# Half-tile loads and stores, and a new interleaving of transposes with Gram products in the pairwise-interaction kernel

A Trainium2 kernel in raw Bass, reviewed for correctness before it was run.

## The reference

~~~python
import numpy as np
import jax
import jax.numpy as jnp
def _softmax(x, axis=-1):
    return jax.nn.softmax(x, axis=axis)
def _gelu(x):
    return jax.nn.gelu(x, approximate=True)
def _silu(x):
    return jax.nn.silu(x)
def _sigmoid(x):
    return jax.nn.sigmoid(x)
def _layernorm(x, axis=-1, eps=1e-05):
    m = jnp.mean(x, axis=axis, keepdims=True)
    v = jnp.var(x, axis=axis, keepdims=True)
    return (x - m) / jnp.sqrt(v + eps)
def _scatter_add(tgt, idx, src, axis=0):
    return tgt.at[idx].add(src)
def _segment_sum(src, seg, n):
    return jax.ops.segment_sum(src, seg, n)
kernel_name = 'mk_rec_standalone_d1_rec_r8_b642ab'
def setup_inputs(seed: int=0):
    np.random.seed(seed)
    _w = jnp.asarray
    def _rec_inputs():
        import jax
        import jax.numpy as jnp
        _rk = jax.random.key(seed)
        r_embeddings = 8.78143e-05 + 1.00007 * jax.random.normal(jax.random.fold_in(_rk, 1), (2048, 27, 128), jnp.float32)
        return r_embeddings
    r_embeddings = _rec_inputs()
    def _L0_rec_setup():
        import jax, jax.numpy as jnp
        import numpy as np
        NUM_FEATURES = 27
        FEATURE_DIM = 128
        BATCH = 2048
        _TRIU_I, _TRIU_J = np.triu_indices(NUM_FEATURES, k=1)
        key = jax.random.key(seed)
        embeddings = jax.random.normal(key, (BATCH, NUM_FEATURES, FEATURE_DIM), dtype=jnp.float32)
        return {'embeddings': embeddings}
    _L0_rec_all = _L0_rec_setup()
    _L0_rec_in = {k: v for k, v in _L0_rec_all.items() if k in ()}
    del _L0_rec_all
    return {'r_embeddings': r_embeddings}
def reference(r_embeddings):
    import jax
    import jax.numpy as jnp
    def _L0_rec_ref(embeddings):
        import jax, jax.numpy as jnp
        import numpy as np
        NUM_FEATURES = 27
        FEATURE_DIM = 128
        BATCH = 2048
        _TRIU_I, _TRIU_J = np.triu_indices(NUM_FEATURES, k=1)
        B = embeddings.shape[0]
        interactions = jnp.einsum('bfd,bgd->bfg', embeddings, embeddings)
        flat_interactions = interactions[:, _TRIU_I, _TRIU_J]
        flat_embeddings = embeddings.reshape(B, -1)
        return jnp.concatenate([flat_embeddings, flat_interactions], axis=1)
    y = _L0_rec_ref(r_embeddings)
    return y
_drawn_inputs = setup_inputs
def setup_inputs(seed=0):
    import zlib
    import numpy as np
    out = dict(_drawn_inputs(seed))
    spreads = {}
    factors = {}
    for name, (base, spread) in spreads.items():
        noise = np.random.default_rng([zlib.crc32(name.encode()), seed]).standard_normal(out[name].shape)
        drawn = base * np.exp(spread * noise) if base else spread * noise
        out[name] = jnp.asarray(drawn.astype(out[name].dtype))
    for name, factor in factors.items():
        out[name] = (out[name] * factor).astype(out[name].dtype)
    return out
~~~

## The kernel before

This version passed the check below.

~~~python
from contextlib import ExitStack
import concourse.bass as bass
from concourse import mybir
F32 = mybir.dt.float32
ALU = mybir.AluOpType
P = 128
GROUP = 4
TILES_PER_SUPER = 4
BANK = 512
def build(nc, x, out):
    batches, feats, dim = x.shape
    assert dim == P and GROUP * feats <= P and batches % (P * TILES_PER_SUPER) == 0
    flat = feats * dim
    n_pairs = feats * (feats - 1) // 2
    firsts = feats - 1
    cols = GROUP * firsts
    used = GROUP * feats - 1
    supers = batches // (P * TILES_PER_SUPER)
    assert supers >= 2
    groups = P // GROUP
    units = 4
    gram_unit = groups // units
    assert gram_unit * P == 2 * BANK
    tr_cut = [(feats * u + units - 1) // units for u in range(units + 1)]
    turn_cut = [(firsts * u + units - 1) // units for u in range(units + 1)]
    pair_at = [f * firsts - f * (f - 1) // 2 for f in range(feats)]
    fills = TILES_PER_SUPER * units + units
    with ExitStack() as ctx:
        def sb(name, shape):
            return ctx.enter_context(nc.sbuf_tensor(name, shape, F32))
        def sem(name):
            return ctx.enter_context(nc.semaphore(name))
        ident = sb("ident", [P, P])
        tile_x = [sb(f"tile_x{s}", [P, feats, dim]) for s in range(TILES_PER_SUPER)]
        xT = [sb(f"xT{s}", [P, P, feats]) for s in range(2)]
        gram = sb("gram", [used, TILES_PER_SUPER * groups, firsts])
        pairs = sb("pairs", [P, GROUP, n_pairs])
        tr_ps = [ctx.enter_context(nc.psum_tensor(f"tr_ps{s}", [P, 2, BANK // P, P], F32)) for s in range(2)]
        gram_ps = [ctx.enter_context(nc.psum_tensor(f"gram_ps{s}", [P, gram_unit, P], F32)) for s in range(2)]
        ident_zero = sem("ident_zero")
        consts_ready = sem("consts_ready")
        first_chunk = [sem(f"first_chunk{u}") for u in range(units)]
        x_loaded = [sem(f"x_loaded{s}") for s in range(TILES_PER_SUPER)]
        x_stored = [sem(f"x_stored{s}") for s in range(TILES_PER_SUPER)]
        tr_filled = sem("tr_filled")
        tr_copied = [sem(f"tr_copied{s}") for s in range(2)]
        gram_filled = sem("gram_filled")
        gram_copied = [sem(f"gram_copied{s}") for s in range(2)]
        block_copied = [sem(f"block_copied{n}") for n in range(2)]
        pairs_stored = sem("pairs_stored")
        last_pairs_stored = sem("last_pairs_stored")
        pairs_free = sem("pairs_free")
        def rows(ap, tile):
            return ap[bass.ds(tile * P, P)]
        def halves(u):
            f0, f1 = tr_cut[u], tr_cut[u + 1]
            mid = f0 + (f1 - f0) // 2
            return (f0, mid), (mid, f1)
        def tr_fill(i, pos):
            return pos % 2, fills // 2 * i + pos // 2
        def turn_pos(final):
            return TILES_PER_SUPER * units if final else fills + 1
        def wait_pairs(eng, i, final):
            for u in (units - 2, units - 1):
                slot, uses = tr_fill(i, turn_pos(final) + u)
                eng.wait_ge(tr_copied[slot], 2 * (uses + 1))
        def pair_rows(i):
            dst = out[bass.ds(i * (P * TILES_PER_SUPER), P * TILES_PER_SUPER)]
            return dst.rearrange("(t b) n -> t b n", b=GROUP)[:, :, flat:flat + n_pairs]
        block = ctx.enter_context(nc.Block())
        @block.sync
        def _(sp):
            def load(tile, slot):
                sp.dma_start(tile_x[slot][:], rows(x, tile)).then_inc(x_loaded[slot], 16)
            def store(tile, slot):
                dst = rows(out, tile)[:, 0:flat].rearrange("p (f d) -> p f d", f=feats)
                sp.dma_start(dst, tile_x[slot][:]).then_inc(x_stored[slot], 16)
            for u in range(units):
                f0, f1 = tr_cut[u], tr_cut[u + 1]
                sp.dma_start(tile_x[0][:, f0:f1, :], x[0:P, f0:f1, :]).then_inc(first_chunk[u], 16)
            for s in range(1, TILES_PER_SUPER):
                load(s, s)
            for u in range(units):
                sp.wait_ge(first_chunk[u], 16)
            store(0, 0)
            with sp.Fori(0, supers - 1) as i:
                for m in range(1, TILES_PER_SUPER + 1):
                    slot, before = m % TILES_PER_SUPER, m - 1
                    sp.wait_ge(x_loaded[slot], 16 * i + 16)
                    store(4 * i + m, slot)
                    sp.wait_ge(tr_filled, fills * i + 4 * before + 4)
                    sp.wait_ge(x_stored[before], 16 * i + 16)
                    load(4 * i + m + 3, before)
            for m in range(1, TILES_PER_SUPER):
                sp.wait_ge(x_loaded[m], 16 * supers)
                store(4 * (supers - 1) + m, m)
            wait_pairs(sp, supers - 1, True)
            sp.dma_start(pair_rows(supers - 1), pairs[:]).then_inc(last_pairs_stored, 16)
            sp.wait_ge(last_pairs_stored, 16)
            for s in range(TILES_PER_SUPER):
                sp.wait_ge(x_stored[s], 16 * supers)
        @block.gpsimd
        def _(pool):
            nc.gpsimd.memset(ident[:], 0.0).then_inc(ident_zero, 1)
            pool.wait_ge(ident_zero, 1)
            nc.gpsimd.affine_select(out=ident[:], in_=ident[:], compare_op=ALU.not_equal, fill=1.0, base=0,
                                    pattern=[[-1, P]], channel_multiplier=1).then_inc(consts_ready, 1)
            pool.sem_inc(pairs_free, 1)
            with pool.Fori(0, supers - 1) as i:
                wait_pairs(pool, i, False)
                pool.dma_start(pair_rows(i), pairs[:]).then_inc(pairs_stored, 16)
                pool.wait_ge(pairs_stored, 16 * i + 16)
                pool.sem_inc(pairs_free, 1)
        @block.tensor
        def _(pe):
            def transpose_unit(i, m, u):
                slot, uses = tr_fill(i, 4 * m + u)
                s = m % TILES_PER_SUPER
                pe.wait_ge(tr_copied[slot], 2 * uses)
                for half, (f0, f1) in enumerate(halves(u)):
                    for f in range(f0, f1):
                        last = nc.tensor.transpose(tr_ps[slot][:, half, f - f0, :], tile_x[s][:, f, :], ident[:])
                last.then_inc(tr_filled, 1)
            def gram_products(i, m, u):
                slot = u % 2
                pe.wait_ge(gram_copied[slot], 2 * (4 * i + m) + u // 2)
                src = xT[m % 2]
                for q in range(gram_unit):
                    b0 = (u * gram_unit + q) * GROUP
                    four = src[:, b0:b0 + GROUP, :]
                    rows_of_four = four.rearrange("p b f -> p (b f)")[:, 1:GROUP * feats]
                    last = nc.tensor.matmul(gram_ps[slot][0:used, q, 0:cols], rows_of_four,
                                            four[:, :, 0:firsts], start=True, stop=True)
                last.then_inc(gram_filled, 1)
            def wait_xT(i, m):
                for u in (units - 2, units - 1):
                    slot, uses = tr_fill(i, 4 * m + u)
                    pe.wait_ge(tr_copied[slot], 2 * (uses + 1))
            def turn_unit(i, u, final):
                slot, uses = tr_fill(i, turn_pos(final) + u)
                pe.wait_ge(tr_copied[slot], 2 * uses)
                for f in range(turn_cut[u], turn_cut[u + 1]):
                    n = f - turn_cut[u]
                    last = nc.tensor.transpose(tr_ps[slot][:, n // 4, n % 4, 0:used], gram[0:used, :, f],
                                               ident[0:used, 0:used])
                last.then_inc(tr_filled, 1)
            def supertile(i, final):
                for m in range(TILES_PER_SUPER):
                    for u in range(units):
                        if (m, u) >= (0, 2):
                            if u == 0:
                                wait_xT(i, m)
                            gram_products(i, m, u)
                        if (m, u) < (0, 1):
                            continue
                        ahead, v = m + 1 + (u + 1) // units, (u + 1) % units
                        if final and ahead >= TILES_PER_SUPER:
                            continue
                        if v == 0:
                            s = ahead % TILES_PER_SUPER
                            arrived = 16 * (ahead // TILES_PER_SUPER) + (0 if s == 0 else 16)
                            pe.wait_ge(x_loaded[s], 16 * i + arrived)
                        transpose_unit(i, ahead, v)
                if not final:
                    wait_xT(i, TILES_PER_SUPER)
                    gram_products(i, TILES_PER_SUPER, 0)
                for slot in range(2):
                    pe.wait_ge(gram_copied[slot], 2 * TILES_PER_SUPER * (i + 1))
                for u in range(units):
                    turn_unit(i, u, final)
                if not final:
                    transpose_unit(i + 1, 1, 1)
                    gram_products(i, TILES_PER_SUPER, 1)
            pe.wait_ge(consts_ready, 1)
            for u in range(units):
                pe.wait_ge(first_chunk[u], 16)
                transpose_unit(0, 0, u)
            wait_xT(0, 0)
            gram_products(0, 0, 0)
            gram_products(0, 0, 1)
            pe.wait_ge(x_loaded[1], 16)
            transpose_unit(0, 1, 0)
            transpose_unit(0, 1, 1)
            with pe.Fori(0, supers - 1) as i:
                supertile(i, False)
            supertile(supers - 1, True)
        def copy_program(eng, copy, me):
            block_rows = [(b, P // 2 if b * feats >= P // 2 else 0, b * feats + firsts)
                          for b in reversed(range(GROUP))]
            def copy_transposes(i, m, u):
                slot, _ = tr_fill(i, 4 * m + u)
                if u == 0 and not (isinstance(i, int) and 4 * i + m < 2):
                    eng.wait_ge(gram_filled, 16 * i + 4 * m - 4)
                eng.wait_ge(tr_filled, fills * i + 4 * m + u + 1)
                f0, f1 = halves(u)[me]
                copy(xT[m % 2][:, :, f0:f1],
                     tr_ps[slot][:, me, 0:f1 - f0, :].rearrange("p f b -> p b f")).then_inc(tr_copied[slot], 1)
            def copy_blocks(i, m, u):
                slot = u % 2
                if slot != me:
                    return
                eng.wait_ge(gram_filled, 16 * i + 4 * m + u + 1)
                t0 = (m % TILES_PER_SUPER) * groups + u * gram_unit
                before = (GROUP - 1) * (2 * (4 * i + m) + u // 2)
                for n, (b, p0, p1) in enumerate(block_rows):
                    if n:
                        eng.wait_ge(block_copied[me], before + n)
                    copy(gram[p0:p1, t0:t0 + gram_unit, :],
                         gram_ps[slot][p0:p1, :, b * firsts:(b + 1) * firsts]
                         ).then_inc(block_copied[me] if n < GROUP - 1 else gram_copied[slot], 1)
            def copy_turns(i, u, final):
                slot, _ = tr_fill(i, turn_pos(final) + u)
                if u == 0:
                    eng.wait_ge(pairs_free, i + 1)
                eng.wait_ge(tr_filled, fills * i + turn_pos(final) + u + 1)
                mine = [f for f in range(turn_cut[u], turn_cut[u + 1]) if (f - turn_cut[u]) // 4 == me]
                for f in mine:
                    n = f - turn_cut[u]
                    src = tr_ps[slot][:, n // 4, n % 4, 0:GROUP * feats].rearrange("p (b g) -> p b g", b=GROUP)
                    last = copy(pairs[:, :, pair_at[f]:pair_at[f] + firsts - f], src[:, :, f:firsts])
                last.then_inc(tr_copied[slot], 1)
            return copy_transposes, copy_blocks, copy_turns
        def run_copies(eng, copy, me):
            copy_transposes, copy_blocks, copy_turns = copy_program(eng, copy, me)
            def supertile(i, final):
                for m in range(TILES_PER_SUPER):
                    for u in range(units):
                        if (m, u) >= (0, 2):
                            copy_blocks(i, m, u)
                        if (m, u) < (0, 1):
                            continue
                        ahead, v = m + 1 + (u + 1) // units, (u + 1) % units
                        if final and ahead >= TILES_PER_SUPER:
                            continue
                        copy_transposes(i, ahead, v)
                for u in range(units):
                    copy_turns(i, u, final)
                if not final:
                    copy_blocks(i, TILES_PER_SUPER, 0)
                    copy_transposes(i + 1, 1, 1)
                    copy_blocks(i, TILES_PER_SUPER, 1)
            for u in range(units):
                copy_transposes(0, 0, u)
            copy_blocks(0, 0, 0)
            copy_blocks(0, 0, 1)
            copy_transposes(0, 1, 0)
            copy_transposes(0, 1, 1)
            with eng.Fori(0, supers - 1) as i:
                supertile(i, False)
            supertile(supers - 1, True)
        @block.vector
        def _(dve):
            run_copies(dve, nc.vector.tensor_copy, 0)
        @block.scalar
        def _(act):
            run_copies(act, nc.scalar.copy, 1)
def kernel(r_embeddings):
    import numpy as np
    import concourse.bacc as bacc
    from concourse.bass_utils import run_bass_kernel_spmd
    x = np.ascontiguousarray(r_embeddings)
    batches, feats, dim = x.shape
    width = feats * dim + feats * (feats - 1) // 2
    nc = bacc.Bacc("TRN2", target_bir_lowering=False, num_devices=1)
    x_dram = nc.dram_tensor("in_x_dram", x.shape, mybir.dt.from_np(x.dtype), kind="ExternalInput").ap()
    out_dram = nc.dram_tensor("out_dram", (batches, width), F32, kind="ExternalOutput").ap()
    build(nc, x_dram, out_dram)
    result = run_bass_kernel_spmd(nc, [{"in_x_dram": x}], core_ids=[0])
    return result.results[0]["out_dram"]
~~~

## The change

The change splits each tile's load and store at feature 14, with a semaphore pair per slot and half, so that a slot's first half can be refilled while its second half is still being transposed. TensorE now waits only for the half that a transpose unit reads. The transposes of the next tile are spread between the Gram products by `FOLLOW`, and only one of them is pulled ahead of the loop body. The turns therefore move to positions 20 to 23 of each 20-fill period, and the copy engines follow the same order.

~~~diff
--- before.py
+++ after.py
@@ -21,8 +21,10 @@
     units = 4
     gram_unit = groups // units
     assert gram_unit * P == 2 * BANK
     tr_cut = [(feats * u + units - 1) // units for u in range(units + 1)]
+    half_cut = [0, tr_cut[units // 2], feats]
+    FOLLOW = [(0,), (1,), (2, 3), ()]
     turn_cut = [(firsts * u + units - 1) // units for u in range(units + 1)]
     pair_at = [f * firsts - f * (f - 1) // 2 for f in range(feats)]
     fills = TILES_PER_SUPER * units + units
     with ExitStack() as ctx:
@@ -39,10 +41,10 @@
         gram_ps = [ctx.enter_context(nc.psum_tensor(f"gram_ps{s}", [P, gram_unit, P], F32)) for s in range(2)]
         ident_zero = sem("ident_zero")
         consts_ready = sem("consts_ready")
         first_chunk = [sem(f"first_chunk{u}") for u in range(units)]
-        x_loaded = [sem(f"x_loaded{s}") for s in range(TILES_PER_SUPER)]
-        x_stored = [sem(f"x_stored{s}") for s in range(TILES_PER_SUPER)]
+        x_loaded = [[sem(f"x_loaded{s}_{h}") for h in range(2)] for s in range(TILES_PER_SUPER)]
+        x_stored = [[sem(f"x_stored{s}_{h}") for h in range(2)] for s in range(TILES_PER_SUPER)]
         tr_filled = sem("tr_filled")
         tr_copied = [sem(f"tr_copied{s}") for s in range(2)]
         gram_filled = sem("gram_filled")
         gram_copied = [sem(f"gram_copied{s}") for s in range(2)]
@@ -58,9 +60,9 @@
             return (f0, mid), (mid, f1)
         def tr_fill(i, pos):
             return pos % 2, fills // 2 * i + pos // 2
         def turn_pos(final):
-            return TILES_PER_SUPER * units if final else fills + 1
+            return TILES_PER_SUPER * units if final else fills
         def wait_pairs(eng, i, final):
             for u in (units - 2, units - 1):
                 slot, uses = tr_fill(i, turn_pos(final) + u)
                 eng.wait_ge(tr_copied[slot], 2 * (uses + 1))
@@ -69,37 +71,44 @@
             return dst.rearrange("(t b) n -> t b n", b=GROUP)[:, :, flat:flat + n_pairs]
         block = ctx.enter_context(nc.Block())
         @block.sync
         def _(sp):
-            def load(tile, slot):
-                sp.dma_start(tile_x[slot][:], rows(x, tile)).then_inc(x_loaded[slot], 16)
-            def store(tile, slot):
-                dst = rows(out, tile)[:, 0:flat].rearrange("p (f d) -> p f d", f=feats)
-                sp.dma_start(dst, tile_x[slot][:]).then_inc(x_stored[slot], 16)
+            def load(tile, slot, h):
+                f0, f1 = half_cut[h], half_cut[h + 1]
+                sp.dma_start(tile_x[slot][:, f0:f1, :], rows(x, tile)[:, f0:f1, :]).then_inc(x_loaded[slot][h], 16)
+            def store(tile, slot, h):
+                f0, f1 = half_cut[h], half_cut[h + 1]
+                dst = rows(out, tile)[:, f0 * dim:f1 * dim].rearrange("p (f d) -> p f d", f=f1 - f0)
+                sp.dma_start(dst, tile_x[slot][:, f0:f1, :]).then_inc(x_stored[slot][h], 16)
             for u in range(units):
                 f0, f1 = tr_cut[u], tr_cut[u + 1]
                 sp.dma_start(tile_x[0][:, f0:f1, :], x[0:P, f0:f1, :]).then_inc(first_chunk[u], 16)
             for s in range(1, TILES_PER_SUPER):
-                load(s, s)
-            for u in range(units):
-                sp.wait_ge(first_chunk[u], 16)
-            store(0, 0)
+                for h in range(2):
+                    load(s, s, h)
+            for h in range(2):
+                for u in range(2 * h, 2 * h + 2):
+                    sp.wait_ge(first_chunk[u], 16)
+                store(0, 0, h)
             with sp.Fori(0, supers - 1) as i:
                 for m in range(1, TILES_PER_SUPER + 1):
                     slot, before = m % TILES_PER_SUPER, m - 1
-                    sp.wait_ge(x_loaded[slot], 16 * i + 16)
-                    store(4 * i + m, slot)
-                    sp.wait_ge(tr_filled, fills * i + 4 * before + 4)
-                    sp.wait_ge(x_stored[before], 16 * i + 16)
-                    load(4 * i + m + 3, before)
+                    for h in range(2):
+                        sp.wait_ge(tr_filled, fills * i + 4 * before + 2 * h + 2)
+                        sp.wait_ge(x_stored[before][h], 16 * i + 16)
+                        load(4 * i + m + 3, before, h)
+                        sp.wait_ge(x_loaded[slot][h], 16 * i + 16)
+                        store(4 * i + m, slot, h)
             for m in range(1, TILES_PER_SUPER):
-                sp.wait_ge(x_loaded[m], 16 * supers)
-                store(4 * (supers - 1) + m, m)
+                for h in range(2):
+                    sp.wait_ge(x_loaded[m][h], 16 * supers)
+                    store(4 * (supers - 1) + m, m, h)
             wait_pairs(sp, supers - 1, True)
             sp.dma_start(pair_rows(supers - 1), pairs[:]).then_inc(last_pairs_stored, 16)
             sp.wait_ge(last_pairs_stored, 16)
             for s in range(TILES_PER_SUPER):
-                sp.wait_ge(x_stored[s], 16 * supers)
+                for h in range(2):
+                    sp.wait_ge(x_stored[s][h], 16 * supers)
         @block.gpsimd
         def _(pool):
             nc.gpsimd.memset(ident[:], 0.0).then_inc(ident_zero, 1)
             pool.wait_ge(ident_zero, 1)
@@ -115,8 +124,10 @@
         def _(pe):
             def transpose_unit(i, m, u):
                 slot, uses = tr_fill(i, 4 * m + u)
                 s = m % TILES_PER_SUPER
+                if u % 2 == 0 and not (isinstance(i, int) and 4 * i + m == 0):
+                    pe.wait_ge(x_loaded[s][u // 2], 16 * i + 16)
                 pe.wait_ge(tr_copied[slot], 2 * uses)
                 for half, (f0, f1) in enumerate(halves(u)):
                     for f in range(f0, f1):
                         last = nc.tensor.transpose(tr_ps[slot][:, half, f - f0, :], tile_x[s][:, f, :], ident[:])
@@ -143,45 +154,40 @@
                     n = f - turn_cut[u]
                     last = nc.tensor.transpose(tr_ps[slot][:, n // 4, n % 4, 0:used], gram[0:used, :, f],
                                                ident[0:used, 0:used])
                 last.then_inc(tr_filled, 1)
+            def gram_and_ahead(i, m, u, final):
+                if u == 0:
+                    wait_xT(i, m)
+                gram_products(i, m, u)
+                if not (final and m == TILES_PER_SUPER - 1):
+                    for v in FOLLOW[u]:
+                        transpose_unit(i, m + 1, v)
             def supertile(i, final):
-                for m in range(TILES_PER_SUPER):
+                transpose_unit(i, 1, 1)
+                for u in range(2, units):
+                    gram_and_ahead(i, 0, u, final)
+                for m in range(1, TILES_PER_SUPER):
                     for u in range(units):
-                        if (m, u) >= (0, 2):
-                            if u == 0:
-                                wait_xT(i, m)
-                            gram_products(i, m, u)
-                        if (m, u) < (0, 1):
-                            continue
-                        ahead, v = m + 1 + (u + 1) // units, (u + 1) % units
-                        if final and ahead >= TILES_PER_SUPER:
-                            continue
-                        if v == 0:
-                            s = ahead % TILES_PER_SUPER
-                            arrived = 16 * (ahead // TILES_PER_SUPER) + (0 if s == 0 else 16)
-                            pe.wait_ge(x_loaded[s], 16 * i + arrived)
-                        transpose_unit(i, ahead, v)
+                        gram_and_ahead(i, m, u, final)
                 if not final:
                     wait_xT(i, TILES_PER_SUPER)
                     gram_products(i, TILES_PER_SUPER, 0)
                 for slot in range(2):
                     pe.wait_ge(gram_copied[slot], 2 * TILES_PER_SUPER * (i + 1))
                 for u in range(units):
                     turn_unit(i, u, final)
                 if not final:
-                    transpose_unit(i + 1, 1, 1)
+                    transpose_unit(i + 1, 1, 0)
                     gram_products(i, TILES_PER_SUPER, 1)
             pe.wait_ge(consts_ready, 1)
             for u in range(units):
                 pe.wait_ge(first_chunk[u], 16)
                 transpose_unit(0, 0, u)
             wait_xT(0, 0)
             gram_products(0, 0, 0)
+            transpose_unit(0, 1, 0)
             gram_products(0, 0, 1)
-            pe.wait_ge(x_loaded[1], 16)
-            transpose_unit(0, 1, 0)
-            transpose_unit(0, 1, 1)
             with pe.Fori(0, supers - 1) as i:
                 supertile(i, False)
             supertile(supers - 1, True)
         def copy_program(eng, copy, me):
@@ -221,31 +227,31 @@
                 last.then_inc(tr_copied[slot], 1)
             return copy_transposes, copy_blocks, copy_turns
         def run_copies(eng, copy, me):
             copy_transposes, copy_blocks, copy_turns = copy_program(eng, copy, me)
+            def blocks_and_ahead(i, m, u, final):
+                copy_blocks(i, m, u)
+                if not (final and m == TILES_PER_SUPER - 1):
+                    for v in FOLLOW[u]:
+                        copy_transposes(i, m + 1, v)
             def supertile(i, final):
-                for m in range(TILES_PER_SUPER):
+                copy_transposes(i, 1, 1)
+                for u in range(2, units):
+                    blocks_and_ahead(i, 0, u, final)
+                for m in range(1, TILES_PER_SUPER):
                     for u in range(units):
-                        if (m, u) >= (0, 2):
-                            copy_blocks(i, m, u)
-                        if (m, u) < (0, 1):
-                            continue
-                        ahead, v = m + 1 + (u + 1) // units, (u + 1) % units
-                        if final and ahead >= TILES_PER_SUPER:
-                            continue
-                        copy_transposes(i, ahead, v)
+                        blocks_and_ahead(i, m, u, final)
                 for u in range(units):
                     copy_turns(i, u, final)
                 if not final:
                     copy_blocks(i, TILES_PER_SUPER, 0)
-                    copy_transposes(i + 1, 1, 1)
+                    copy_transposes(i + 1, 1, 0)
                     copy_blocks(i, TILES_PER_SUPER, 1)
             for u in range(units):
                 copy_transposes(0, 0, u)
             copy_blocks(0, 0, 0)
+            copy_transposes(0, 1, 0)
             copy_blocks(0, 0, 1)
-            copy_transposes(0, 1, 0)
-            copy_transposes(0, 1, 1)
             with eng.Fori(0, supers - 1) as i:
                 supertile(i, False)
             supertile(supers - 1, True)
         @block.vector
~~~

## The check

The check is the build for the chip, then a run in the instruction-level simulator with its race detector on. The run must end, and the outputs must be finite and agree with the reference within bounds. The ways it can end:

A. it passes
B. a data race: two accesses to the same memory (SBUF, PSUM or DRAM) that nothing orders, a PSUM bank conflict among them
C. a semaphore race: a wait that different increments can meet, or an increment or clear that is not ordered with a wait and can change what the wait sees
D. deadlock or hang: instructions wait on each other for ever, whether the build finds the cycle, the simulator stops, or the run times out
E. NaN or inf turns up in an output or on the way
F. wrong values: finite, but they differ from the reference by more than the check allows
G. a read of memory that was never written or still holds another tile's data, or an access out of bounds
H. the build refuses the kernel: no space, an operand or instruction that the hardware rules do not allow, or a check of the builder such as low-precision accumulation
I. the chip stops the program with an error

## The review, before the run

Numbers used: `supers` = 4, `tr_cut` = [0,7,14,21,27], `half_cut` = [0,14,27], `turn_cut` = [0,7,13,20,26], `fills` = 20.

**Transpose positions (the place deserving least trust).**
- The prologue fills 0–3 and then `transpose_unit(0, 1, 0)` at 4.
- A loop trip fills 20i+5, then 6,7 after Gram (0,2). Tiles 2, 3 and 4 take 8–19, and the turns take 20–23.
- `transpose_unit(i + 1, 1, 0)` is 20(i+1)+4 = 20i+24, and the next trip opens with 25. There is no gap and no repeat.
- The final trip stops at 15 and turns at 16–19, matching `turn_pos(True)`.
- Every `tr_filled` wait in the copiers equals position+1.
- Total fills are 80, so each `tr_copied` slot ends at 80. The final `wait_pairs` asks for 2·(39+1) = 80.

**tr_ps reuse.** Position p waits for 2·(p//2) on its slot. Neither copier can run a use ahead, because the refill needs both. DVE reads bank 0 and ACT bank 1 of a slot, in transposes (`halves`) and in turns (`(f - turn_cut[u]) // 4 == me`). No bank is shared in time.

**x_loaded.**
- Slots 1–3 get one prologue load plus three loop loads: 64, as the tail waits.
- Slot 0 gets only loop loads, so tile 4i+4 arrives at 16i+16.
- `pe.wait_ge(x_loaded[s][u // 2], 16 * i + 16)` is right for m=1..3, for m=4 (slot 0), and for (i+1,1,0), where it becomes 16i+32.
- Odd units follow their even unit in program order. Tile 0 is covered by `first_chunk`.
- Units 0,1 read features 0–13 and units 2,3 read 14–26, exactly the halves.

**Refilling tile_x.**
- `fills * i + 4 * before + 2 * h + 2` covers units 2h and 2h+1 of tile `before`.
- For `before`=0 and i≥1 that tile was transposed at 20i−4..20i−1, and the wait reaches into the previous turns. It is stricter than needed, so safe.
- `x_stored[before][h]` ≥ 16i+16 closes the read by the store. Slot 0 has the prologue store plus three, slots 1–3 three plus one: all 64.
- Each semaphore has one DMA in flight at a time, since a slot's next load follows its store, which followed its previous load. That avoids the mixed-completion hazard the Trainium skill page "DMA: Bandwidth & Descriptors" describes.

**xT reuse.** Tile T's unit 0 copy waits for `gram_filled` ≥ 4(T−1), so the products of T−2 are done. For (i+1,1,0) this is 16i+16. Units 1–3 follow in each copier's order. `wait_xT` on units 2 and 3 covers both slots and both copiers.

**gram, gram_ps, pairs.**
- Gram units still run in order: (i,4,0) before the turns, (i,4,1) after.
- `copy_blocks(i, TILES_PER_SUPER, 0)` overwrites group 0 only after `copy_turns` has waited for `tr_filled` 20i+24, so all turn reads are finished.
- `gram_copied` ≥ 8(i+1) counts exactly this super's copies.
- GpSimd waits for positions 22 and 23, and `pairs_free` reaches 4.

**Deadlock.**
- PE and copiers share one order except that the (4,0) block copy comes after the turns. PE's next need for it is Gram (i+1,0,2), which comes later. Each PE wait on `tr_copied` or `gram_copied` names an earlier copier step.
- On SP, load-before-store makes trip i, m=1 wait for turns of trip i−1. Those need only tile 4i, loaded in trip i−1.
- Transposes 16–19 of trip i need slot 0, loaded at m=1 of the same trip, before any wait on them.
- `x_loaded[0]` at m=4 was issued at m=1.

**Shapes and values.** Output columns `f0 * dim:f1 * dim` are 0–1791 and 1792–3455, disjoint from the pairs. Slicing a dynamically offset AP was already done in the store and `pair_rows`. Arithmetic is unchanged. Turn reads stop at column 106, inside the 107 written. About 33 semaphores are used. More register-held offsets on SP leave a small build risk.

Chances: A 93%, B 2%, C 1%, D 2%, E 0%, F 0.5%, G 0.5%, H 1%, I 0%.
Forecast: A.

## The result

The version passed the check.

## Why

The version passed with the race detector on. No runs with a part left out are shown, so the reasons below come from counting in the code. The slips are not run.

**Fill numbering.** `tr_filled`, `tr_copied` and the choice of `tr_ps` slot all depend on one shared count.
- The prologue makes fills 0–4.
- Loop trip i makes 20i+5 to 20i+19 for tiles, 20i+20 to 20i+23 for the turns, and 20i+24 for `transpose_unit(i + 1, 1, 0)`.
- The old order made unit 0 of tile 4i+5 as fill 20i+20, ahead of the turns; that unit now follows them at 20i+24, so `turn_pos` had to drop from `fills + 1` to `fills`.
- Had it stayed, turn unit 1 on PE would wait for `tr_copied[0]` at 20i+22 while the copiers, at turn unit 0, wait for `tr_filled` at 20i+22. PE makes that fill only after its own wait, so neither side could move.

**Order on the copiers.** `FOLLOW` drives both `gram_and_ahead` and `blocks_and_ahead`, so fills and copies have one order. The (4, 0) block copy alone comes later than its Gram, after the turns. PE first needs it at Gram (i+1, 0, 2), behind the turns on both sides.

**Half boundary.** `half_cut = [0, tr_cut[units // 2], feats]` cuts at 14, where unit 2 starts. The wait `if u % 2 == 0` therefore covers exactly two units. A cut at `feats // 2`, which is 13, would let unit 1 read feature 13 after waiting only for half 0, and nothing would order that read against the load of half 1.

**Arrival counts.** `pe.wait_ge(x_loaded[s][u // 2], 16 * i + 16)` serves every slot.
- Slots 1–3 have one prologue load before the loop.
- Slot 0's first tile is counted on `first_chunk`, so its loop load in trip i brings it to 16i+16, needed at m = 4.
- The call with i+1 raises the bound to 16i+32 for the next tile in slot 1.

**Refill of a half.** `sp.wait_ge(tr_filled, fills * i + 4 * before + 2 * h + 2)` orders PE's reads before the load, and `sp.wait_ge(x_stored[before][h], 16 * i + 16)` orders the outgoing store before it. For slot 0 in trips after the first, the wait also reaches into the previous turns, which is later than needed. Without `2 * h`, a wait of `+ 2` for both halves would let half 1 of slots 1–3, and of slot 0 in the first trip, be overwritten before units 2 and 3 had read it.

**DMA completions.** Each half has its own load and store semaphores, and each has at most one transfer in flight. With one semaphore for both halves, increments from half 1 could help meet a wait meant for half 0. The Trainium skill page "DMA: Bandwidth & Descriptors" warns of this sharing.

**gram.** PE waits for `gram_copied` at 8(i+1) on both slots before the turns. The next super's blocks overwrite `gram` only after each copier has passed the turn wait at 20i+24.

**SP.** The load now precedes the store within a step. The load waits on slot `before`, whose store was issued one step earlier, and each store waits on a load issued in an earlier step or trip, so SP never waits on its own later work.

The pass does not settle whether the new order is faster. It also does not show other batch sizes, and it does not show which waits have slack.

## On a chip

No chip run is shown, so real DMA arrival times and any gain in speed stay open. By the code, every reuse traced above is ordered by a semaphore, and each load or store semaphore carries one transfer at a time. That meets the rule of the skill page "DMA: Bandwidth & Descriptors" that only the full increment of 16 shows the data has landed.

## The review in hindsight

The forecast was right. The deciding step was the list of transpose positions: 0 to 4 in the prologue, 20i+5 to 20i+19, turns at 20i+20 to 20i+23, then "20i+24, and the next trip opens with 25. There is no gap and no repeat." That checks `turn_pos`, the copiers' `tr_filled` waits and the `tr_ps` slots at once, and the moved prefetch could most easily have broken it.

The review also matched the half boundary to the units ("Units 0,1 read features 0–13 and units 2,3 read 14–26, exactly the halves") and counted slot 0 separately from slots 1–3.

One link in the deadlock argument is thin. It says the turns of trip i−1 "need only tile 4i", but their copies also wait on `pairs_free`, which GpSimd raises after the previous pairs store. GpSimd reaches that store after waits on earlier copies and earlier pairs stores, none of them on later SP work, so the conclusion holds.

## What to carry to other kernels

When a change moves one stage across a loop boundary, number every fill of the shared counter through prologue, loop, tail and last trip, then check that each wait for a fill reaches that fill's position plus one without counting a fill that can come only after the waiter, and that the slot parity agrees. When a transfer is split, check that the cut falls on a boundary of the reading units and that no two transfers whose waits must tell them apart are in flight on one semaphore. Count slots with a different prologue separately, since the same threshold can stand for a different load.
